# A change to a kernel

A Trainium2 kernel in raw Bass. Each change is traced through the code before it is run; then its result is given, and at the end why.

## The inputs

From the reference program:

~~~python
kernel_name = 'mk_gps_d2_gnn_r32_a1f4c3'
~~~

The reference program's inputs, by name, type and shape:

~~~text
x: float32 [3125, 256]
src: int32 [53125]
dst: int32 [53125]
L0_gnn_eps_down: float32 []
L0_gnn_W1_down: float32 [256, 64]
L0_gnn_lng_down: float32 [64]
L0_gnn_lnb_down: float32 [64]
L0_gnn_W2_down: float32 [64, 256]
L0_gnn_eps_up: float32 []
L0_gnn_W1_up: float32 [256, 64]
L0_gnn_lng_up: float32 [64]
L0_gnn_lnb_up: float32 [64]
L0_gnn_W2_up: float32 [64, 256]
L0_gnn_ln1_g: float32 [256]
L0_gnn_ln1_b: float32 [256]
L0_gnn_ln2_g: float32 [256]
L0_gnn_ln2_b: float32 [256]
L0_gnn_dir_emb: float32 [2, 256]
L0_mix_Wqkv: float32 [768, 256]
L0_mix_ln1_g: float32 [256]
L0_mix_ln1_b: float32 [256]
L0_mix_W1: float32 [256, 256]
L0_mix_b1: float32 [256]
L0_mix_W2: float32 [256, 256]
L0_mix_b2: float32 [256]
L0_mix_ln2_g: float32 [256]
L0_mix_ln2_b: float32 [256]
L0_ffn_gamma: float32 [256]
L0_ffn_beta: float32 [256]
L0_ffn_Wr: float32 [256, 8]
L0_ffn_br: float32 [8]
L0_ffn_W1: float32 [8, 256, 512]
L0_ffn_b1: float32 [8, 512]
L0_ffn_W2: float32 [8, 512, 256]
L0_ffn_b2: float32 [8, 256]
L1_gnn_W1: float32 [256, 256]
L1_gnn_b1: float32 [256]
L1_gnn_W2: float32 [256, 256]
L1_gnn_att_src: float32 [256]
L1_gnn_att_dst: float32 [256]
L1_gnn_b2: float32 [256]
L1_mix_Wq: float32 [256, 256]
L1_mix_Wkv: float32 [512, 256]
L1_mix_Wproj: float32 [256, 256]
L1_mix_bproj: float32 [256]
L1_ffn_gate_w: float32 [256, 16]
L1_ffn_gate_b: float32 [16]
L1_ffn_w1: float32 [16, 256, 512]
L1_ffn_w2: float32 [16, 256, 512]
L1_ffn_w3: float32 [16, 512, 256]
~~~

## The kernel

This version passes the check below. Parts that the changes do not touch are left out, as marked.

~~~python
from contextlib import ExitStack
import concourse.bass as bass
from concourse import mybir
F32 = mybir.dt.float32
BF16 = mybir.dt.bfloat16
F16 = mybir.dt.float16
I32 = mybir.dt.int32
ALU = mybir.AluOpType
ACT = mybir.ActivationFunctionType
AX = mybir.AxisListType
NODES = 3125
EDGES = 53125
C = 256
KC = C // 128
ROWS = 125
TILES = NODES // ROWS
GROUP = 5
GROUPS = TILES // GROUP
# ... lines 19 to 26 left out
CH = 128
# ... lines 28 to 31 left out
CHUNK_ROWS = 512
DMA_ROWS = 112
START = 1
# ... lines 35 to 37 left out
def rows_dma(eng, out, in_, sem):
    eng.dma_start(out[0:DMA_ROWS], in_[0:DMA_ROWS]).then_inc(sem, 16)
    eng.dma_start(out[DMA_ROWS:ROWS], in_[DMA_ROWS:ROWS]).then_inc(sem, 16)
class Memory:
    def __init__(self, nc, stack, stage):
        self.nc, self.stack, self.stage = nc, stack, stage
# ... lines 44 to 46 left out
    def sb(self, name, shape, dt=F32):
        return self.stack.enter_context(self.nc.sbuf_tensor(f"{self.stage}_{name}", list(shape), dt))
    def ps(self, name, shape=(128, 512), dt=F32):
        return self.stack.enter_context(self.nc.psum_tensor(f"{self.stage}_{name}", list(shape), dt))
    def sem(self, name, start=START):
        self.sems.append(self.nc.alloc_semaphore(f"{self.stage}_{name}"))
        self.starts.append(start)
        return self.sems[-1]
    def block(self):
        for sem, start in zip(self.sems, self.starts):
            if start:
                self.nc.gpsimd.sem_inc(sem, start)
        self.nc.all_engine_barrier()
        return self.stack.enter_context(self.nc.Block())
# ... lines 61 to 79 left out
        last = nc.vector.scalar_tensor_tensor(out(u), out(u), rstd[:, u:u + 1], shift, ALU.mult, ALU.add)
    return last
def split3(dve, nc, whole, rest, parts):
    nc.vector.tensor_copy(parts[0], whole)
    dve.drain()
    nc.vector.tensor_tensor(rest, whole, parts[0], ALU.subtract)
    dve.drain()
    nc.vector.tensor_copy(parts[1], rest)
    dve.drain()
    return nc.vector.tensor_tensor(parts[2], rest, parts[1], ALU.subtract)
def transpose_group(nc, K, rows, banks):
    for k in range(KC):
        for u in range(GROUP):
            out = banks[k][:, u * ROWS:(u + 1) * ROWS] if u < 4 else banks[2][:, k * ROWS:(k + 1) * ROWS]
            last = nc.tensor.transpose(out, rows[:, u, k * 128:(k + 1) * 128], K.ident_f[0:ROWS, 0:ROWS])
    return last
def copy_transposed(nc, dst, banks, fn=ACT.Copy, bias=None):
    for k in range(KC):
        more = {} if bias is None else {"bias": bias[:, k:k + 1]}
        nc.scalar.activation(dst[:, k, 0:4 * ROWS], banks[k][:, 0:4 * ROWS], fn, **more)
        last = nc.scalar.activation(dst[:, k, 4 * ROWS:GROWS], banks[2][:, k * ROWS:(k + 1) * ROWS], fn, **more)
    return last
def matmul_group(nc, banks, block, weight, xt):
    for lo, hi in SPLIT:
        out = banks[block][:, 0:4 * ROWS] if lo == 0 else banks[2][:, block * ROWS:(block + 1) * ROWS]
        for k in range(KC):
            last = nc.tensor.matmul(out, weight(k), xt[:, k, lo:hi], start=(k == 0), stop=(k == KC - 1))
# ... lines 107 to 110 left out
def two_by_two(eng, count, body):
    with eng.Fori(0, count // 2) as i:
        body(i * 2, 0, i)
        body(i * 2 + 1, 1, i)
    body(count - 1, 0, count // 2)
# ... lines 116 to 122 left out
def after_first(eng, body):
    with eng.Fori(0, GROUPS // 2) as i:
        body(i * 2 + 1, 1)
        body(i * 2 + 2, 0)
def constants(nc, K):
    with ExitStack() as st:
        m = Memory(nc, st, "const")
        zeroed = m.sem("zeroed")
        block = m.block()
        @block.gpsimd
        def _(pool):
            nc.gpsimd.memset(K.zeros[:], 0.0)
            nc.gpsimd.memset(K.ones[:], 1.0)
            nc.gpsimd.memset(K.ident_f[:], 0.0)
            nc.gpsimd.memset(K.ident_b[:], 0.0).then_inc(zeroed, 1)
            pool.wait_ge(zeroed, 1 + START)
            for ident in (K.ident_f, K.ident_b):
                nc.gpsimd.affine_select(out=ident[:], in_=ident[:], compare_op=ALU.not_equal, fill=1.0,
                                        base=0, pattern=[[-1, 128]], channel_multiplier=1)
            nc.gpsimd.iota(K.number_f[:], [[1, 128]], base=0, channel_multiplier=0,
# ... lines 143 to 149 stand in the diff
        wkv = m.sb("wkv", (128, KC, 2 * C))
        wq = m.sb("wq", (128, KC, C))
        stats, mv = m.sb("stats", (ROWS, GROUP, 6)), m.sb("mv", (ROWS, GROUP, 2))
        var_eps, std, rstd = (m.sb(n, (ROWS, GROUP)) for n in ("var_eps", "std", "rstd"))
# ... lines 154 to 158 left out
        y_rest = m.sb("y_rest", (ROWS, GROUP, y_width))
        ps_t = [m.ps(f"ps_t{i}") for i in range(3)]
# ... lines 161 to 163 left out
        ps_acc = [acc[:, h * 129:(h + 1) * 129] for h in range(KC)]
        w_in, var_ready, std_ready, xn_ready, xn_saved = (
            m.sem(n) for n in ("w_in", "var_ready", "std_ready", "xn_ready", "xn_saved"))
        t_done, xt_ready, y_done, y_used, kv_done, kv_read, kv_exp, key_ready, key_used = (
# ... lines 168 to 180 stand in the diff
            nc.vector.memset(K.kv[:], 0.0)
# ... lines 182 to 187 stand in the diff
                dve.wait_ge(std_ready, g + 1 + START)
                nc.vector.reciprocal(rstd[:], std[:])
                dve.drain()
                dve.wait_ge(t_done, g + START)
# ... lines 192 to 196 left out
            def group(g, b, then):
                for u in range(GROUP):
                    t = g * GROUP + u
                    dve.wait_ge(y_done, t + 1 + START)
                    y = ps_y[u % 2][0:ROWS, 0:y_width]
                    if y_scale is None:
                        nc.vector.tensor_scalar(K.Y[:, t, 0:y_width], y, 0.0, None, ALU.add).then_inc(y_used, 1)
                    else:
                        nc.vector.tensor_scalar(K.Y[:, t, 0:y_width], y, y_scale[:, bass.ds(t, 1)], None,
# ... lines 206 to 212 left out
                tiles = bass.ds(g * GROUP, GROUP)
                split3(dve, nc, K.Y[:, tiles, 0:y_width], y_rest[:],
                       [K.Yp[:, tiles, i * y_width:(i + 1) * y_width] for i in range(3)])
                dve.wait_ge(q_read, g + 2 + START)
                for h in range(KC):
                    last = nc.vector.scalar_tensor_tensor(K.QT[:, h, bass.ds(g * GROWS, GROWS)],
                                                          e_q[:, h, :], 1.0, r_q[:, h, :], ALU.min, ALU.add)
                last.then_inc(q_used, 1)
            overlapped(dve, GROUPS, (statistics, normalise), group)
# ... lines 222 to 228 left out
        def _(pool):
            with pool.Fori(0, GROUPS) as g:
                pool.wait_ge(xn_ready, g + 1 + START)
                nc.gpsimd.tensor_copy(K.XN[:, bass.ds(g * GROUP, GROUP), :], xn[:]).then_inc(xn_saved, 1)
        @block.scalar
        def _(act):
# ... lines 235 to 237 left out
            def transposed(g, b):
                act.wait_ge(t_done, g + 1 + START)
                copy_transposed(nc, xt[b], ps_t).then_inc(xt_ready, 1)
            def group(g, b, then):
                for u in range(GROUP):
# ... lines 243 to 248 left out
                    nc.scalar.activation(val[:, u % 2, :, 0:128],
                                         ps_kv[u % 2][0:ROWS, C:2 * C].rearrange("p (k f) -> p k f", k=KC),
                                         ACT.Copy).then_inc(kv_exp, 1)
# ... lines 252 to 257 left out
                for dst, fn in ((e_q, ACT.Exp), (r_q, ACT.Relu)):
                    last = copy_transposed(nc, dst, ps_t, fn)
# ... lines 260 to 262 left out
        def _(pe):
# ... lines 264 to 272 left out
            def transposes(g, b):
                pe.wait_ge(xn_ready, g + 1 + START)
                pe.wait_ge(q_read, g + START)
                transpose_group(nc, K, xn, ps_t).then_inc(t_done, 1)
# ... lines 277 to 304 left out
def mix_tail_l0(nc, K, D):
    with ExitStack() as st:
# ... lines 307 to 317 left out
        ps_t = [m.ps(f"ps_t{i}") for i in range(3)]
        ps_a = [m.ps(f"ps_a{i}") for i in range(2)]
        ps_o = [m.ps(f"ps_o{i}") for i in range(2)]
        w_in, qt_ready, a_done, a_used = (m.sem(n) for n in ("w_in", "qt_ready", "a_done", "a_used"))
        var_ready, std_ready = ([m.sem(n + str(i)) for i in range(2)] for n in ("var_ready", "std_ready"))
        x1_ready, t_done, x1t_ready, h_done, ht_ready, o_done, o_used = (
            m.sem(n) for n in ("x1_ready", "t_done", "x1t_ready", "h_done", "ht_ready", "o_done", "o_used"))
        block = m.block()
        @block.sync
        def _(sp):
            sp.dma_start(w1[:], D["L0_mix_W1"].rearrange("(k p) o -> p k o", p=128)).then_inc(w_in, 16)
            sp.dma_start(w2[:], D["L0_mix_W2"].rearrange("(k p) o -> p k o", p=128)).then_inc(w_in, 16)
            sp.dma_start(b1[:], D["L0_mix_b1"]).then_inc(w_in, 16)
            for n, name in enumerate(("ln1_g", "ln1_b", "ln2_g", "ln2_b", "b2")):
                sp.dma_start(vec[:, n, :], D["L0_mix_" + name].partition_broadcast(ROWS)).then_inc(w_in, 16)
            sp.wait_ge(w_in, 8 * 16 + START)
        @block.gpsimd
        def _(pool):
            def copy(g, b):
                pool.wait_ge(a_done, (g - 1) * GROUP + START)
                nc.gpsimd.tensor_copy(qt[b][:], K.QT[:, :, bass.ds(g * GROWS, GROWS)]).then_inc(qt_ready, 1)
            after_first(pool, copy)
# ... lines 340 to 383 left out
        def _(act):
# ... lines 385 to 387 left out
            def mlp(g, b, then):
                act.wait_ge(t_done, g + 1 + START)
                copy_transposed(nc, x1t, ps_t).then_inc(x1t_ready, 1)
                then(0)
                act.wait_ge(h_done, g + 1 + START)
                copy_transposed(nc, ht, ps_t, ACT.Gelu, b1).then_inc(ht_ready, 1)
                root(g, 1)
            act.wait_ge(w_in, 8 * 16 + START)
            overlapped(act, GROUPS, (lambda g, b: root(g, 0),), mlp)
        @block.tensor
        def _(pe):
            def attention(g, b, lo, hi):
# ... lines 400 to 404 left out
                for u in range(lo, hi):
# ... lines 406 to 412 left out
            def mlp(g, b, then):
# ... lines 414 to 416 left out
                transpose_group(nc, K, x1[b], ps_t).then_inc(t_done, 1)
                then(1)
                pe.wait_ge(x1t_ready, g + 1 + START)
                for h in range(KC):
                    last = matmul_group(nc, ps_t, h, lambda k: w1[:, k, h * 128:(h + 1) * 128], x1t)
# ... lines 422 to 431 left out
            overlapped(pe, GROUPS, (lambda g, b: attention(g, b, 0, 2), lambda g, b: attention(g, b, 2, GROUP)), mlp)
def build_adjacency(nc, K, D):
    with ExitStack() as st:
        m = Memory(nc, st, "adj")
# ... lines 436 to 461 left out
        more_s = [m.sb(f"more_s{i}", (CH, ROWS), BF16) for i in range(2)]
        more_k = [m.sb(f"more_k{i}", (CH, TILES * WIN), BF16) for i in range(2)]
        key_here = [m.sb(f"key_here{i}", (CH, FIXED)) for i in range(2)]
# ... lines 465 to 473 stand in the diff
                               "stored", "tile_used"))
        block = m.block()
        @block.sync
        def _(sp):
# ... lines 478 to 484 stand in the diff
                         adj[b][:].rearrange("p t d -> p (t d)"), stored)
                sp.wait_ge(t_read, t + 1 + START)
                rows_dma(sp, K.adj_t[bass.ds(t, 1)].rearrange("t p n -> (t p) n"), adj_t[b][:], stored)
                sp.wait_ge(stored, t * 64 + 64 + START)
# ... lines 489 to 495 stand in the diff
                           allow_small_or_imprecise_dtypes=True)
            nc.gpsimd.iota(win_first[:], [[WIN, WINS]], base=0, channel_multiplier=0,
                           allow_small_or_imprecise_dtypes=True)
            nc.gpsimd.iota(win_key[:], [[WIN * TILES, WINS]], base=0, channel_multiplier=0,
                           allow_small_or_imprecise_dtypes=True)
            nc.gpsimd.iota(chunk_no[:], [[1, 4]], base=0, channel_multiplier=4,
                           allow_small_or_imprecise_dtypes=True).then_inc(made, 1)
            pool.wait_ge(span_ready, 1 + START)
# ... lines 504 to 509 stand in the diff
            dve.wait_ge(e_in, 48 + START)
            v.tensor_copy(src_f[:], src_i[:])
            v.tensor_copy(dst_f[:], dst_i[:])
# ... lines 513 to 528 left out
            v.tensor_reduce(least[:], dst_rows[:], AX.X, ALU.min)
            v.tensor_reduce(most[:], dst_rows[:], AX.X, ALU.max)
            dve.wait_ge(made, 1 + START)
# ... lines 532 to 543 left out
            last.then_inc(span_ready, 1)
            dve.wait_ge(spread, 1 + START)
            v.tensor_reduce(ends[:], span_all[0:1].rearrange("p a q w -> p a w q"), AX.X, ALU.max)
# ... lines 547 to 554 left out
            v.tensor_reduce(most_chunks[:], row[:, 1, :], AX.X, ALU.max)
# ... lines 556 to 558 left out
            v.tensor_copy(table[:, WINS:WINS + 1], most_chunks[:]).then_inc(table_ready, 1)
            dve.wait_ge(table_ready, 1 + START)
            more = dve.value_load(table[:, WINS:WINS + 1], min_val=1, max_val=MORE_MAX)
            def tile(t, b, i):
                for w in range(WPT):
                    win, half = t * WPT + w, (b * WPT + w) % 2
                    first = dve.value_load(table[:, bass.ds(win, 1)], min_val=0, max_val=CHUNKS)
                    with dve.Fori(0, more) as n:
                        dve.wait_ge(more_used[half], (i * WPT + (b * WPT + w) // 2) * more + n + 1 + START)
                        v.tensor_scalar(more_s[half][:], K.number_row[:, 0:ROWS],
                                        low_all[:, bass.ds(first + n + FIXED, 1)], None, ALU.is_equal)
                        v.tensor_scalar(more_k[half][:], key_row[:], win_key[:, bass.ds(win, 1)],
                                        key_all[:, bass.ds(first + n + FIXED, 1)], ALU.add,
                                        ALU.is_equal).then_inc(more_ready[half], 1)
                    dve.wait_ge(win_done, win + 1 + START)
                    v.tensor_scalar(key_here[half][:], key_all[:, bass.ds(first, FIXED)],
                                    win_key[:, bass.ds(win, 1)], None, ALU.subtract).then_inc(keyed, 1)
                    v.tensor_tensor(one_s[half][:], K.number_row[:, None, 0:ROWS].to_broadcast((CH, FIXED, ROWS)),
                                    low_all[:, bass.ds(first, FIXED)][:, :, None].to_broadcast((CH, FIXED, ROWS)),
# ... lines 578 to 582 left out
            two_by_two(dve, TILES, tile)
        @block.scalar
        def _(act):
            def tile(t, b, i):
                for w in range(WPT):
# ... lines 588 to 590 left out
                        act.wait_ge(tile_used, t + 1 + START)
                    for bank, (a, z) in enumerate(((0, 20), (20, 25))):
                        last = nc.scalar.activation(
                            adj[b][:, a:z, w * WIN:(w + 1) * WIN],
# ... lines 595 to 607 stand in the diff
            pe.nop().then_inc(win_done, 2)
            pe.nop().then_inc(more_used[0], 1)
            pe.nop().then_inc(more_used[1], 1)
            pe.wait_ge(table_ready, 1 + START)
# ... lines 612 to 617 left out
            def tile(t, b, i):
                for w in range(WPT):
# ... lines 620 to 626 left out
                        pe.wait_ge(more_ready[half], (i * WPT + (b * WPT + w) // 2) * more + n + 1 + START)
                        add(ps_w[w % 2], more_s[half][:], more_k[half][:], False, False).then_inc(more_used[half], 1)
                    for j in range(1, FIXED - 1):
                        fixed(j, False, False)
# ... lines 631 to 640 stand in the diff
        rows_dma(sp, buffers[c], source[bass.ds(t, 1)].rearrange("t p n -> (t p) n"), arrived[c])
    for t in range(4):
        load(t, t)
    with sp.Fori(1, TILES // 4) as j:
        for c in range(4):
            sp.wait_ge(used, j * 4 + (c - 3) + START)
            load(j * 4 + c, c)
    sp.wait_ge(used, TILES - 4 + START)
    load(TILES - 1, (TILES - 1) % 4)
    for c in range(4):
        sp.wait_ge(arrived[c], (TILES + 3 - c) // 4 * 32 + START)
def four_by_four(eng, body):
    with eng.Fori(0, TILES // 4) as j:
# ... lines 654 to 689 stand in the diff
        m = Memory(nc, st, "up")
        adj_t = [m.sb(f"adj_t{i}", (ROWS, NODES), BF16) for i in range(4)]
        agg_t = m.sb("agg_t", (128, NODES))
        ps = [m.ps(f"ps{i}") for i in range(7)]
        arrived = [m.sem(f"in{i}") for i in range(4)]
        used, summed, moved, turned = m.sem("used"), m.sem("summed"), m.sem("moved"), m.sem("turned")
        block = m.block()
        @block.sync
        def _(sp):
            load_tiles(sp, adj_t, K.adj_t, arrived, used)
        @block.tensor
        def _(pe):
            for i, (a, z) in enumerate(cuts):
                zero_bank(nc, K, ps[i], z - a, start=True)
            def tile(t, b, i):
                pe.wait_ge(arrived[b], (i + 1) * 32 + START)
                for half in range(2):
                    for n, (a, z) in enumerate(cuts):
                        last = nc.tensor.matmul(ps[n][:, 0:z - a], K.Yp[:, t, half * 128:half * 128 + 128],
                                                adj_t[b][:, a:z], start=False, stop=False)
                last.then_inc(used, 1)
            four_by_four(pe, tile)
# ... lines 712 to 720 left out
        def _(act):
            act.wait_ge(summed, 1 + START)
            for i, (a, z) in enumerate(cuts):
                nc.scalar.activation(agg_t[:, a:z], ps[i][:, 0:z - a], ACT.Copy).then_inc(moved, 1)
        @block.vector
        def _(dve):
            dve.wait_ge(turned, 1 + START)
            for i in range(7):
                n = min(4, TILES - 4 * i)
                nc.vector.tensor_reduce(K.AGG[:, 4 * i:4 * i + n, :],
                                        ps[i][0:ROWS, 0:n * 128].rearrange("p (t i f) -> p t f i", i=2, f=64),
                                        AX.X, ALU.add)
def gin_tail(nc, K, stage, D, way, base, out):
    first = way == "down"
    with ExitStack() as st:
        m = Memory(nc, st, stage)
        w2 = m.sb("w2", (64, C))
        wy = m.sb("wy", (128, KC, 64))
# ... lines 739 to 750 left out
        ps_t = [m.ps(f"ps_t{i}") for i in range(3)]
# ... lines 752 to 754 left out
        w_in, hid_ready, h_done, hid_moved, o_done, o_used = (
            m.sem(n) for n in ("w_in", "hid_ready", "h_done", "hid_moved", "o_done", "o_used"))
        var_ready, std_ready = ([m.sem(n + str(i)) for i in range(2)] for n in ("var_ready", "std_ready"))
        row_ready, t_done, xt_ready, y_done, y_used = (
            m.sem(n) for n in ("row_ready", "t_done", "xt_ready", "y_done", "y_used"))
        base_ready, row_saved = m.sem("base_ready"), m.sem("row_saved")
        block = m.block()
        loads = 8 if first else 7
        @block.gpsimd
        def _(pool):
            pool.wait_ge(w_in, loads * 16 + START)
            def tile(g, b, i):
                tiles = bass.ds(g * GROUP, GROUP)
                pool.wait_ge(o_used, (g if b == 0 else g - 1) * 3 + START)
                nc.gpsimd.tensor_tensor(base_d[b][:], base[:, tiles, :],
                                        direction[:].unsqueeze(1).broadcast_to([ROWS, GROUP, C]),
                                        ALU.add).then_inc(base_ready, 1)
                if first:
                    pool.wait_ge(row_ready, g + 1 + START)
                    nc.gpsimd.tensor_copy(out[:, tiles, :], row[:]).then_inc(row_saved, 1)
            two_by_two(pool, GROUPS, tile)
        @block.sync
        def _(sp):
# ... lines 778 to 786 left out
            if first:
                sp.dma_start(wy[:], D[g + "W1_up"].rearrange("(k p) o -> p k o", p=128)).then_inc(w_in, 16)
            sp.wait_ge(w_in, loads * 16 + START)
        @block.vector
        def _(dve):
# ... lines 792 to 809 left out
            def group(g, b, then):
                tiles = bass.ds(g * GROUP, GROUP)
                if first:
                    dve.wait_ge(t_done, g + START)
# ... lines 814 to 818 left out
                for k, (lo, hi) in enumerate(PAIRS):
                    dve.wait_ge(o_done, g * 3 + k + 1 + START)
                    v.tensor_tensor(row[:, lo:hi, :],
                                    ps_o[k % 2][0:ROWS, 0:(hi - lo) * C].rearrange("p (u c) -> p u c", c=C),
                                    base_d[b][:, lo:hi, :], ALU.add).then_inc(o_used, 1)
# ... lines 824 to 842 left out
        def _(act):
            def hidden(g, b):
# ... lines 845 to 848 left out
                nc.scalar.activation(hid_t[:, 500:625], ps_h[1][0:64, 0:125], ACT.Copy).then_inc(hid_moved, 1)
            def group(g, b, then):
# ... lines 851 to 854 left out
                if first:
                    act.wait_ge(t_done, g + 1 + START)
                    copy_transposed(nc, xt, ps_t).then_inc(xt_ready, 1)
# ... lines 858 to 860 left out
        def _(pe):
# ... lines 862 to 869 left out
            def group(g, b, then):
# ... lines 871 to 879 left out
                else:
                    pe.wait_ge(row_ready, g + 1 + START)
                    pe.wait_ge(xt_ready, g + START)
                    transpose_group(nc, K, row, ps_t).then_inc(t_done, 1)
# ... lines 884 to 895 left out
        self.layer = layer
# ... lines 897 to 900 left out
def route(nc, K, D, X):
    E, L0 = X.n, X.layer == 0
    names = ("L0_ffn_Wr", "L0_ffn_br") if L0 else ("L1_ffn_gate_w", "L1_ffn_gate_b")
    with ExitStack() as st:
# ... lines 905 to 936 left out
        ps_t = [m.ps(f"ps_t{i}") for i in range(3)]
        ps_l, ps_p, ps_s, ps_r = m.ps("ps_l"), m.ps("ps_p"), m.ps("ps_s"), m.ps("ps_r")
        w_in, var_ready, std_ready, row_ready, saved, t_done, xt_ready, l_done, l_used, gap_ready, grown_ready = (
            m.sem(n) for n in ("w_in", "var_ready", "std_ready", "row_ready", "saved", "t_done", "xt_ready",
                               "l_done", "l_used", "gap_ready", "grown_ready"))
        picks_ready, counted, made, filled, hot_ready, hot_used, rows_found = (
            m.sem(n) for n in ("picks_ready", "counted", "made", "filled", "hot_ready", "hot_used", "rows_found"))
        block = m.block()
# ... lines 945 to 947 left out
        def _(sp):
# ... lines 949 to 959 left out
            sp.wait_ge(saved, GROUPS * 32 + START)
            sp.wait_ge(w_in, loads * 16 + START)
        @block.gpsimd
        def _(pool):
            nc.gpsimd.memset(below[:], 1.0).then_inc(filled, 1)
            pool.wait_ge(filled, 1 + START)
            nc.gpsimd.affine_select(out=below[:], in_=below[:], compare_op=ALU.is_gt, fill=0.0,
                                    base=0, pattern=[[1, ROWS]], channel_multiplier=-1)
            nc.gpsimd.iota(tile_no[:], [[128, X.slot_tiles]], base=0, channel_multiplier=0,
                           allow_small_or_imprecise_dtypes=True)
            nc.gpsimd.iota(node[:], [[ROWS, TILES]], base=0, channel_multiplier=1,
                           allow_small_or_imprecise_dtypes=True).then_inc(made, 1)
        @block.vector
        def _(dve):
# ... lines 974 to 984 left out
            dve.wait_ge(made, 1 + START)
            def prepare(g, b):
                r = row[b]
                if not isinstance(g, int):
                    dve.wait_ge(t_done, (g - 1) + START)
# ... lines 990 to 1090 left out
        def _(act):
# ... lines 1092 to 1094 left out
            def group(g, b, then):
                if L0:
                    then(0)
                act.wait_ge(t_done, g + 1 + START)
                copy_transposed(nc, xt, ps_t).then_inc(xt_ready, 1)
# ... lines 1100 to 1104 left out
        def _(pe):
            pe.wait_ge(w_in, loads * 16 + START)
            def group(g, b, i):
                pe.wait_ge(row_ready, g + 1 + START)
                pe.wait_ge(xt_ready, g + START)
                transpose_group(nc, K, row[b], ps_t).then_inc(t_done, 1)
# ... lines 1111 to 1138 left out
def experts(nc, K, D, X):
    L0, H = X.layer == 0, X.hidden
    HB = H // 128
    with ExitStack() as st:
        m = Memory(nc, st, f"experts{X.layer}")
        idx = [m.sb(f"idx{i}", (128, 1), I32) for i in range(2)]
        rows = [m.sb(f"rows{i}", (128, C)) for i in range(2)]
# ... lines 1146 to 1154 left out
        ps_t = m.ps("ps_t")
# ... lines 1156 to 1164 left out
        block = m.block()
# ... lines 1166 to 1204 left out
        def _(pool):
            def gather(t, b, i):
                pool.wait_ge(rows_used, t + START)
                nc.gpsimd.tensor_copy(idx[b][:], K.slot_row[:, bass.ds(t, 1)]).then_inc(idx_ready, 1)
                pool.wait_ge(idx_ready, t + 1 + START)
                carry(pool, m)
                nc.gpsimd.indirect_dma_start(
                    out=rows[b][:], out_offset=None, in_=K.rows_dram.rearrange("t p c -> (t p) c"),
                    in_offset=bass.IndirectOffsetOnAxis(ap=idx[b][:, 0:1], axis=0)).then_inc(rows_in[b], 16)
            two_by_two(pool, X.slot_tiles, gather)
        @block.tensor
        def _(pe):
# ... lines 1217 to 1241 left out
            def down(t, b, i):
# ... lines 1243 to 1267 left out
        def _(act):
            def move(t, b, i):
                act.wait_ge(rows_used, t + 2 + START)
                nc.scalar.activation(xt[b][:].rearrange("p k s -> p (k s)"), ps_t[:, 0:C], ACT.Copy).then_inc(xt_ready, 1)
# ... lines 1272 to 1283 left out
            def store(t, b, i):
                act.wait_ge(out_ready, t + 2 + START)
                act.dma_start(K.slot_out[bass.ds(t * 128, 128), :], out[b][:]).then_inc(stored[b], 16)
# ... lines 1287 to 1322 left out
def combine(nc, K, X, result):
    with ExitStack() as st:
# ... lines 1325 to 1329 left out
        block = m.block()
        @block.gpsimd
        def _(pool):
            def group(g, b, i):
                pool.wait_ge(added, (g if b == 0 else g - 1) + START)
                nc.gpsimd.tensor_copy(slot_g[b][:], K.slot[:, bass.ds(g * (GROUP * 2), GROUP * 2)]).then_inc(copied, 1)
                pool.wait_ge(copied, g + 1 + START)
                carry(pool, m)
                for n in range(GROUP * 2):
                    nc.gpsimd.indirect_dma_start(
                        out=got[b][:, n, :], out_offset=None, in_=K.slot_out[0:X.slot_tiles * 128, :],
                        in_offset=bass.IndirectOffsetOnAxis(ap=slot_g[b][:, n:n + 1], axis=0)).then_inc(gathered[b], 16)
            two_by_two(pool, GROUPS, group)
# ... lines 1343 to 1357 left out
        def _(sp):
            if result is not None:
                view = result.rearrange("(t p) c -> p t c", p=ROWS)
                with sp.Fori(0, GROUPS) as g:
                    sp.wait_ge(added, g + 1 + START)
                    tiles = bass.ds(g * GROUP, GROUP)
                    for a, z in ((0, DMA_ROWS), (DMA_ROWS, ROWS)):
                        sp.dma_start(view[a:z, tiles, :], K.X[a:z, tiles, :]).then_inc(stored, 16)
                sp.wait_ge(stored, GROUPS * 32 + START)
def degree_scale(nc, K):
    with ExitStack() as st:
# ... lines 1369 to 1371 left out
        block = m.block()
        @block.vector
        def _(dve):
            nc.vector.tensor_scalar(deg[:], K.DEG[:], 1.0, None, ALU.add).then_inc(ready, 1)
            dve.wait_ge(rooted, 1 + START)
            nc.vector.reciprocal(K.DINV[:], K.DINV[:])
        @block.scalar
        def _(act):
            act.wait_ge(ready, 1 + START)
            nc.scalar.activation(K.DINV[:], deg[:], ACT.Sqrt).then_inc(rooted, 1)
def mix_tail_l1(nc, K, D):
    with ExitStack() as st:
# ... lines 1384 to 1390 left out
        ps_t = [m.ps(f"ps_t{i}") for i in range(3)]
        ps_a = [m.ps(f"ps_a{i}") for i in range(2)]
        ps_o = [m.ps(f"ps_o{i}") for i in range(2)]
        w_in, qt_ready, a_done, a_used, att_ready, t_done, att_t_ready, o_done, o_used = (
            m.sem(n) for n in ("w_in", "qt_ready", "a_done", "a_used", "att_ready", "t_done", "att_t_ready",
                               "o_done", "o_used"))
        block = m.block()
        @block.sync
        def _(sp):
            sp.dma_start(w[:], D["L1_mix_Wproj"].rearrange("(k p) o -> p k o", p=128)).then_inc(w_in, 16)
            sp.dma_start(bias[:], D["L1_mix_bproj"].partition_broadcast(ROWS)).then_inc(w_in, 16)
            sp.wait_ge(w_in, 32 + START)
        @block.gpsimd
        def _(pool):
            def copy(g, b):
                pool.wait_ge(a_done, (g - 1) * GROUP + START)
                nc.gpsimd.tensor_copy(qt[b][:], K.QT[:, :, bass.ds(g * GROWS, GROWS)]).then_inc(qt_ready, 1)
            after_first(pool, copy)
        @block.vector
        def _(dve):
            dve.wait_ge(w_in, 32 + START)
            def attention(g, b):
                dve.wait_ge(t_done, g + START)
# ... lines 1414 to 1442 left out
        def _(act):
            with act.Fori(0, GROUPS) as g:
                act.wait_ge(t_done, g + 1 + START)
                copy_transposed(nc, att_t, ps_t).then_inc(att_t_ready, 1)
        @block.tensor
        def _(pe):
# ... lines 1449 to 1463 left out
            def project(g, b, then):
                pe.wait_ge(att_ready, g + 1 + START)
                pe.wait_ge(att_t_ready, g + START)
                transpose_group(nc, K, att, ps_t).then_inc(t_done, 1)
# ... lines 1468 to 1477 left out
def gcn(nc, K, D):
    with ExitStack() as st:
        m = Memory(nc, st, "gcn")
        adj = [m.sb(f"adj{i}", (ROWS, TILES * ROWS), BF16) for i in range(4)]
# ... lines 1482 to 1485 left out
        arrived = [m.sem(f"in{i}") for i in range(4)]
        b_in, done, used = m.sem("b_in"), m.sem("done"), m.sem("used")
        block = m.block()
        @block.sync
        def _(sp):
            sp.dma_start(bias[:], D["L1_gnn_b1"].partition_broadcast(ROWS)).then_inc(b_in, 16)
            load_tiles(sp, adj, K.adj, arrived, done)
        @block.tensor
        def _(pe):
            def tile(t, c, j):
                b = c % 2
                pe.wait_ge(arrived[c], (j + 1) * 32 + START)
                pe.wait_ge(used, (t if c == 0 else t - 1) + START)
                for s in range(TILES):
                    w = adj[c][:, s * ROWS:(s + 1) * ROWS]
                    nc.tensor.matmul(ps_a[b][0:ROWS, :], w, K.Yp[:, s, 0:512], start=(s == 0), stop=(s == TILES - 1))
                    last = nc.tensor.matmul(ps_b[b][0:ROWS, 0:C], w, K.Yp[:, s, 512:768],
                                            start=(s == 0), stop=(s == TILES - 1))
                last.then_inc(done, 1)
            four_by_four(pe, tile)
        @block.vector
        def _(dve):
            dve.wait_ge(b_in, 16 + START)
            def tile(t, b, i):
                dve.wait_ge(done, t + 1 + START)
                nc.vector.tensor_tensor(acc[:], ps_a[b][0:ROWS, 0:C], K.Y[:, t, :], ALU.add)
                dve.drain()
                nc.vector.tensor_tensor(acc[:], acc[:], ps_a[b][0:ROWS, C:2 * C], ALU.add)
                dve.drain()
                nc.vector.tensor_tensor(acc[:], acc[:], ps_b[b][0:ROWS, 0:C], ALU.add).then_inc(used, 1)
                dve.drain()
                nc.vector.scalar_tensor_tensor(acc[:], acc[:], K.DINV[:, bass.ds(t, 1)], bias[:], ALU.mult, ALU.add)
                dve.drain()
                nc.vector.tensor_scalar(K.XN[:, t, :], acc[:], 0.0, None, ALU.max)
                dve.drain()
            two_by_two(dve, TILES, tile)
def gat_project(nc, K, D):
    with ExitStack() as st:
# ... lines 1524 to 1531 left out
        ps_t = [m.ps(f"ps_t{i}") for i in range(3)]
        ps_y = [m.ps(f"ps_y{i}") for i in range(2)]
        w_in, row_ready, t_done, xt_ready, y_done, y_used, src_ready, turned, line_ready, line_out, spread = (
            m.sem(n) for n in ("w_in", "row_ready", "t_done", "xt_ready", "y_done", "y_used", "src_ready",
                               "turned", "line_ready", "line_out", "spread"))
        block = m.block()
        @block.sync
        def _(sp):
            sp.dma_start(w[:], D["L1_gnn_W2"].rearrange("(k p) o -> p k o", p=128)).then_inc(w_in, 16)
            sp.dma_start(vec[:, 0, :], D["L1_gnn_att_src"].partition_broadcast(ROWS)).then_inc(w_in, 16)
            sp.dma_start(vec[:, 1, :], D["L1_gnn_att_dst"].partition_broadcast(ROWS)).then_inc(w_in, 16)
            sp.wait_ge(w_in, 48 + START)
            sp.wait_ge(line_ready, 1 + START)
            sp.dma_start(K.src_line, line[:]).then_inc(line_out, 16)
            sp.wait_ge(line_out, 16 + START)
            sp.dma_start(K.SRC[:], K.src_line.rearrange("t p -> (t p)").partition_broadcast(ROWS)).then_inc(spread, 16)
            sp.wait_ge(spread, 16 + START)
        @block.gpsimd
        def _(pool):
            def copy(g, b):
                pool.wait_ge(t_done, (g - 1) + START)
                nc.gpsimd.tensor_copy(row[b][:], K.XN[:, bass.ds(g * GROUP, GROUP), :]).then_inc(row_ready, 1)
            after_first(pool, copy)
        @block.scalar
        def _(act):
            with act.Fori(0, GROUPS) as g:
                act.wait_ge(t_done, g + 1 + START)
                copy_transposed(nc, xt, ps_t).then_inc(xt_ready, 1)
        @block.vector
        def _(dve):
# ... lines 1562 to 1580 left out
            nc.vector.tensor_copy(line[:], ps_t[0][0:TILES, 0:ROWS]).then_inc(line_ready, 1)
        @block.tensor
        def _(pe):
            pe.wait_ge(w_in, 48 + START)
            def group(g, b):
                rows = row[b]
                if isinstance(g, int):
                    rows = K.XN
# ... lines 1589 to 1591 left out
                transpose_group(nc, K, rows, ps_t).then_inc(t_done, 1)
# ... lines 1593 to 1603 left out
            nc.tensor.transpose(ps_t[0][0:TILES, 0:ROWS], at_src[:], K.ident_f[0:ROWS, 0:ROWS]).then_inc(turned, 1)
def gat(nc, K, D):
    quads = [(a, min(a + 4, TILES)) for a in range(0, TILES, 4)]
    NQ = len(quads)
    with ExitStack() as st:
# ... lines 1609 to 1617 left out
        ps_t = [m.ps(f"ps_t{i}") for i in range(4)]
        ps_o = [m.ps(f"ps_o{i}") for i in range(2)]
        arrived = [m.sem(f"in{i}") for i in range(4)]
        b_in, scored, first_exp, exped, weighed, t_done, t_read, o_done, o_used = (
            m.sem(n) for n in ("b_in", "scored", "first_exp", "exped", "weighed", "t_done",
                               "t_read", "o_done", "o_used"))
        block = m.block()
# ... lines 1625 to 1628 left out
        def _(sp):
            sp.dma_start(bias[:], D["L1_gnn_b2"].partition_broadcast(ROWS)).then_inc(b_in, 16)
            load_tiles(sp, cnt, K.adj_t, arrived, weighed)
        @block.vector
        def _(dve):
            v = nc.vector
            def own_loop(t, b, c, use):
                dve.wait_ge(arrived[c], use * 32 + START)
# ... lines 1637 to 1723 left out
        def _(act):
            def exponentials(t, b):
                act.wait_ge(scored, t + 1 + START)
                if not isinstance(t, int) or t >= 2:
                    act.wait_ge(t_done, (t - 1) * NQ + START)
# ... lines 1729 to 1732 left out
            def move(t):
                for n, (a, z) in enumerate(quads):
                    act.wait_ge(t_done, t * NQ + n + 1 + START)
                    nc.scalar.activation(prob_t[:, a * ROWS:z * ROWS], ps_t[n % 4][0:ROWS, 0:(z - a) * ROWS],
                                         ACT.Copy).then_inc(t_read, 1)
# ... lines 1738 to 1749 left out
        def _(pe):
            def tile(t, b, i):
                pe.wait_ge(weighed, t + 1 + START)
                for n, (a, z) in enumerate(quads):
                    pe.wait_ge(t_read, t * NQ + max(n - 3, 0) + START)
                    for s in range(a, z):
                        last = nc.tensor.transpose(ps_t[n % 4][0:ROWS, (s - a) * ROWS:(s - a + 1) * ROWS],
                                                   prob[b][:, s * ROWS:(s + 1) * ROWS], K.ident_f[0:ROWS, 0:ROWS])
                    last.then_inc(t_done, 1)
                pe.wait_ge(o_used, (t if b == 0 else t - 1) + START)
                for n, (a, z) in enumerate(quads):
                    pe.wait_ge(t_read, t * NQ + n + 1 + START)
# ... lines 1762 to 1765 left out
            two_by_two(pe, TILES, tile)
class Kept:
    pass
def program(nc, D, result):
    X0, X1 = Experts(0), Experts(1)
    slots = 128 * max(X0.slot_tiles, X1.slot_tiles)
    K = Kept()
    K.adj = nc.dram_tensor("adjacency", (TILES, ROWS, TILES * ROWS), BF16).ap()
    K.adj_t = nc.dram_tensor("adjacency_t", (TILES, ROWS, NODES), BF16).ap()
    K.rows_dram = nc.dram_tensor("expert_rows", (TILES, ROWS, C), F32).ap()
    K.slot_out = nc.dram_tensor("slot_out", (slots, C), F32).ap()
    K.src_line = nc.dram_tensor("src_line", (TILES, ROWS), F32).ap()
    with ExitStack() as all_:
        def sb(stack, name, shape, dt=F32):
            return stack.enter_context(nc.sbuf_tensor(name, list(shape), dt))
        K.X = sb(all_, "X", (ROWS, TILES, C))
        K.ident_f, K.ident_b = sb(all_, "ident_f", (128, 128)), sb(all_, "ident_b", (128, 128), BF16)
        K.number_row, K.number_f = sb(all_, "number_row", (128, 128), F16), sb(all_, "number_f", (128, 128))
        K.zeros, K.ones = sb(all_, "zeros", (1, 512)), sb(all_, "ones", (128, 128))
        K.DEG, K.DINV, K.AT_DST = (sb(all_, n, (ROWS, TILES)) for n in ("DEG", "DINV", "AT_DST"))
        K.slot, K.gate = sb(all_, "slot", (ROWS, TILES * 2), I32), sb(all_, "gate", (ROWS, TILES, 2))
        K.slot_row = sb(all_, "slot_row", (128, slots // 128), I32)
# ... lines 1788 to 1802 stand in the diff
        route(nc, K, D, X0)
        experts(nc, K, D, X0)
        combine(nc, K, X0, None)
        with ExitStack() as layer:
            K.XN, K.Y = sb(layer, "XN1", (ROWS, TILES, C)), sb(layer, "Y1", (ROWS, TILES, C))
            with ExitStack() as early:
                K.QT = sb(early, "QT1", (128, KC, NODES))
                K.Yp = sb(early, "Yp1", (ROWS, TILES, 3 * C), BF16)
                degree_scale(nc, K)
                front(nc, K, "front1", D["L1_gnn_W1"], C, D["L1_mix_Wkv"], D["L1_mix_Wq"], K.DINV)
                mix_tail_l1(nc, K, D)
                gcn(nc, K, D)
            K.SRC = sb(layer, "SRC", (ROWS, NODES))
            gat_project(nc, K, D)
            gat(nc, K, D)
        route(nc, K, D, X1)
        experts(nc, K, D, X1)
        combine(nc, K, X1, result)
def lay_out(inputs):
# ... lines 1822 to 1824 left out
    a["L0_mix_Wq"] = np.ascontiguousarray(wqkv[:C].T)
    a["L0_mix_Wkv"] = np.ascontiguousarray(wqkv[C:].T)
# ... lines 1827 to 1833 left out
    for name, e in (("src", src), ("dst", dst)):
        cols = np.full(CHUNKS_PAD * CH, NODES, np.int32)
        cols[:EDGES] = e
        a[name + "_cols"] = np.ascontiguousarray(cols.reshape(CHUNKS_PAD, CH).T)
    rows = np.full(CHUNK_ROWS * CH, NODES, np.int32)
    rows[:EDGES] = dst
    a["dst_rows"] = rows.reshape(128, 4 * CH)
    return a
def kernel(**inputs):
# ... lines 1843 to 1847 left out
    D = {k[3:]: nc.dram_tensor(k, v.shape, mybir.dt.from_np(v.dtype), kind="ExternalInput").ap()
         for k, v in arrays.items()}
    out = nc.dram_tensor("out", (NODES, C), F32, kind="ExternalOutput").ap()
# ... lines 1851 to 1853 left out
~~~

## The check

Each version is built for the chip and then run in the instruction-level simulator with its race detector on. The run must end, and the outputs must be finite and agree with the reference within bounds. A version can fail by a data race, a semaphore race, a deadlock, NaN or inf, wrong values, a read of memory that it has not written, or a refusal by the build. The simulator fills memory that was never written with NaN and refuses most reads of bytes that still belong to an earlier tile.

## Change 1, to the kernel above

~~~diff
--- before.py
+++ after.py
@@ -143,7 +143,7 @@
                            allow_small_or_imprecise_dtypes=True)
             nc.gpsimd.iota(K.number_row[:], [[1, 128]], base=0, channel_multiplier=0,
                            allow_small_or_imprecise_dtypes=True)
-def front(nc, K, stage, w_y, y_width, w_kv, w_q, y_scale):
+def front(nc, K, stage, w_y, y_width, w_kv, w_q, y_scale, x_from=None):
     with ExitStack() as st:
         m = Memory(nc, st, stage)
         wy = m.sb("wy", (128, KC, y_width))
@@ -168,13 +168,28 @@
             m.sem(n) for n in ("t_done", "xt_ready", "y_done", "y_used", "kv_done", "kv_read", "kv_exp",
                                "key_ready", "key_used"))
         q_done, q_read, q_used, sum_done = m.sem("q_done"), m.sem("q_read"), m.sem("q_used"), m.sem("sum_done")
+        x_in = [m.sem(f"x_in{i}") for i in range(2)]
         block = m.block()
         @block.sync
         def _(sp):
+            def rows(g):
+                if x_from is not None:
+                    lo = g * GROUP
+                    if g >= 2:
+                        sp.wait_ge(x_in[g % 2], g // 2 * 32 + START)
+                    rows_dma(sp, K.X[:, lo:lo + GROUP, :],
+                             x_from[lo * ROWS:(lo + GROUP) * ROWS].rearrange("(t p) c -> p t c", p=ROWS), x_in[g % 2])
+            rows(0)
+            sp.dma_start(wy[:], w_y.rearrange("(k p) o -> p k o", p=128)).then_inc(w_in, 16)
             sp.dma_start(wkv[:], w_kv.rearrange("(k p) o -> p k o", p=128)).then_inc(w_in, 16)
+            rows(1)
             sp.dma_start(wq[:], w_q.rearrange("(k p) o -> p k o", p=128)).then_inc(w_in, 16)
-            sp.dma_start(wy[:], w_y.rearrange("(k p) o -> p k o", p=128)).then_inc(w_in, 16)
+            for g in range(2, GROUPS):
+                rows(g)
             sp.wait_ge(w_in, 48 + START)
+            if x_from is not None:
+                sp.wait_ge(x_in[0], 96 + START)
+                sp.wait_ge(x_in[1], 64 + START)
         @block.vector
         def _(dve):
             nc.vector.memset(val[:], 1.0)
@@ -182,6 +197,8 @@
             if y_width == 64:
                 nc.vector.memset(K.Yp[:, :, 192:193], 1.0)
             def statistics(g, b):
+                if x_from is not None:
+                    dve.wait_ge(x_in[b], (g - b) * 16 + 32 + START)
                 layer_norm_stats(dve, nc, lambda u: K.X[:, g * GROUP + u, :], stats, mv, var_eps,
                                  GROUP).then_inc(var_ready, 1)
             def normalise(g, b):
@@ -465,9 +482,15 @@
         adj = [m.sb(f"tile{i}", (ROWS, TILES, ROWS), BF16) for i in range(2)]
         adj_t = [m.sb(f"tile_t{i}", (ROWS, NODES), BF16) for i in range(2)]
         ps_w = [[m.ps(f"ps_w{i}{j}") for j in range(2)] for i in range(2)]
-        ps_t = [m.ps(f"ps_t{i}", (128, 1024), BF16) for i in range(4)]
-        x_in, e_in, made, span_ready, spread, table_ready = (
-            m.sem(n) for n in ("x_in", "e_in", "made", "span_ready", "spread", "table_ready"))
+        ps_t = [m.ps(f"ps_t{i}", (128, 1024), BF16) for i in range(3)]
+        ps_d = m.ps("ps_d")
+        parts = [m.sb(f"parts{i}", (ROWS, 193)) for i in range(2)]
+        two_parts = m.sb("two_parts", (ROWS, 64))
+        e_in, made, span_ready, spread, table_ready = (
+            m.sem(n) for n in ("e_in", "made", "span_ready", "spread", "table_ready"))
+        first_read, down_done, parts_ready, half_summed = (
+            m.sem(n) for n in ("first_read", "down_done", "parts_ready", "half_summed"))
+        parts_free = m.sem("parts_free", start=2)
         more_ready, more_used = ([m.sem(n + str(i)) for i in range(2)] for n in ("more_ready", "more_used"))
         keyed, one_ready, win_done, win_read, t_done, t_read, stored, tile_used = (
             m.sem(n) for n in ("keyed", "one_ready", "win_done", "win_read", "t_done", "t_read",
@@ -478,7 +501,6 @@
             sp.dma_start(src_i[:], D["src_cols"]).then_inc(e_in, 16)
             sp.dma_start(dst_i[:], D["dst_cols"]).then_inc(e_in, 16)
             sp.dma_start(dst_rows_i[:], D["dst_rows"]).then_inc(e_in, 16)
-            rows_dma(sp, K.X, D["x"].rearrange("(t p) c -> p t c", p=ROWS), x_in)
             def store(t, b, i):
                 sp.wait_ge(win_read, t * WPT + WPT + START)
                 rows_dma(sp, K.adj[bass.ds(t, 1)].rearrange("t p n -> (t p) n"),
@@ -489,7 +511,6 @@
                 sp.nop().then_inc(tile_used, 1)
             sp.nop().then_inc(tile_used, 2)
             two_by_two(sp, TILES, store)
-            sp.wait_ge(x_in, 32 + START)
         @block.gpsimd
         def _(pool):
             nc.gpsimd.iota(key_row[:], [[1, TILES], [TILES, WIN]], base=0, channel_multiplier=0,
@@ -504,6 +525,15 @@
             nc.gpsimd.partition_all_reduce(span_all[:].rearrange("p a q w -> p (a q w)"),
                                            span[:].rearrange("p a q w -> p (a q w)"), 128,
                                            bass.bass_isa.ReduceOp.max).then_inc(spread, 1)
+            def sums(t, b, i):
+                pool.wait_ge(parts_ready, t + 1 + START)
+                pool.wait_ge(parts_free, t + 2)
+                nc.gpsimd.tensor_tensor(two_parts[:], parts[b][:, 0:64], parts[b][:, 64:128],
+                                        ALU.add).then_inc(half_summed, 1)
+                pool.wait_ge(half_summed, t + 1 + START)
+                nc.gpsimd.tensor_tensor(K.AGG[:, t, :], two_parts[:], parts[b][:, 128:192], ALU.add)
+                nc.gpsimd.tensor_copy(K.DEG[:, bass.ds(t, 1)], parts[b][:, 192:193]).then_inc(parts_free, 1)
+            two_by_two(pool, TILES, sums)
         @block.vector
         def _(dve):
             v = nc.vector
@@ -595,13 +625,18 @@
                             ps_w[w % 2][bank][0:ROWS, 0:(z - a) * WIN].rearrange("p (s d) -> p s d", d=WIN),
                             ACT.Copy)
                     last.then_inc(win_read, 1)
-                act.wait_ge(t_done, t + 1 + START)
-                for n in range(4):
-                    z = min((n + 1) * 8, TILES) - n * 8
+                act.wait_ge(t_done, t * 2 + 1 + START)
+                for n in range(3):
                     last = nc.scalar.activation(
-                        adj_t[b][:, n * 8 * ROWS:(n * 8 + z) * ROWS].rearrange("p (u s) -> p u s", s=ROWS),
-                        ps_t[n][0:ROWS, 0:z * 128].rearrange("p (u s) -> p u s", s=128)[:, :, 0:ROWS], ACT.Copy)
-                last.then_inc(t_read, 1)
+                        adj_t[b][:, n * 8 * ROWS:(n + 1) * 8 * ROWS].rearrange("p (u s) -> p u s", s=ROWS),
+                        ps_t[n][0:ROWS, 0:8 * 128].rearrange("p (u s) -> p u s", s=128)[:, :, 0:ROWS], ACT.Copy)
+                    if n == 0:
+                        last.then_inc(first_read, 1)
+                act.wait_ge(down_done, t + 1 + START)
+                act.wait_ge(parts_free, t + 1)
+                nc.scalar.activation(parts[b][:], ps_d[0:ROWS, 0:193], ACT.Copy).then_inc(parts_ready, 1)
+                act.wait_ge(t_done, t * 2 + 2 + START)
+                nc.scalar.activation(adj_t[b][:, 24 * ROWS:NODES], ps_t[0][0:ROWS, 0:ROWS], ACT.Copy).then_inc(t_read, 1)
             two_by_two(act, TILES, tile)
         @block.tensor
         def _(pe):
@@ -631,10 +666,18 @@
                     fixed(FIXED - 1, False, True).then_inc(win_done, 1)
                 pe.wait_ge(win_read, t * WPT + WPT + START)
                 pe.wait_ge(t_read, t + START)
-                for s in range(TILES):
+                for s in range(24):
                     last = nc.tensor.transpose(ps_t[s // 8][0:ROWS, (s % 8) * 128:(s % 8) * 128 + ROWS],
                                                adj[b][:, s, :], K.ident_b[0:ROWS, 0:ROWS])
                 last.then_inc(t_done, 1)
+                pe.wait_ge(parts_ready, t + START)
+                for s in range(TILES):
+                    last = nc.tensor.matmul(ps_d[0:ROWS, 0:193], adj[b][:, s, :], K.Yp[:, s, 0:193],
+                                            start=(s == 0), stop=(s == TILES - 1))
+                last.then_inc(down_done, 1)
+                pe.wait_ge(first_read, t + 1 + START)
+                nc.tensor.transpose(ps_t[0][0:ROWS, 0:ROWS], adj[b][:, 24, :],
+                                    K.ident_b[0:ROWS, 0:ROWS]).then_inc(t_done, 1)
             two_by_two(pe, TILES, tile)
 def load_tiles(sp, buffers, source, arrived, used):
     def load(t, c):
@@ -654,36 +697,6 @@
         for c in range(4):
             body(j * 4 + c, c, j)
     body(TILES - 1, 0, TILES // 4)
-def gin_down(nc, K):
-    with ExitStack() as st:
-        m = Memory(nc, st, "down")
-        adj = [m.sb(f"adj{i}", (ROWS, TILES * ROWS), BF16) for i in range(4)]
-        ps = [m.ps(f"ps{i}") for i in range(2)]
-        arrived = [m.sem(f"in{i}") for i in range(4)]
-        adj_used, done, used = m.sem("adj_used"), m.sem("done"), m.sem("used")
-        block = m.block()
-        @block.sync
-        def _(sp):
-            load_tiles(sp, adj, K.adj, arrived, done)
-        @block.tensor
-        def _(pe):
-            def tile(t, c, j):
-                b = c % 2
-                pe.wait_ge(arrived[c], (j + 1) * 32 + START)
-                pe.wait_ge(used, (t if c == 0 else t - 1) + START)
-                for s in range(TILES):
-                    last = nc.tensor.matmul(ps[b][0:ROWS, 0:193], adj[c][:, s * ROWS:(s + 1) * ROWS],
-                                            K.Yp[:, s, 0:193], start=(s == 0), stop=(s == TILES - 1))
-                last.then_inc(done, 1)
-            four_by_four(pe, tile)
-        @block.vector
-        def _(dve):
-            def tile(t, b, i):
-                dve.wait_ge(done, t + 1 + START)
-                nc.vector.tensor_reduce(K.AGG[:, t, :], ps[b][0:ROWS, 0:192].rearrange("p (i f) -> p f i", i=3),
-                                        AX.X, ALU.add)
-                nc.vector.tensor_copy(K.DEG[:, bass.ds(t, 1)], ps[b][0:ROWS, 192:193]).then_inc(used, 1)
-            two_by_two(dve, TILES, tile)
 def gin_up(nc, K):
     cuts = [(a, min(a + 500, NODES)) for a in range(0, NODES, 500)]
     with ExitStack() as st:
@@ -1788,15 +1801,15 @@
         K.owner, K.fresh = sb(all_, "owner", (1, 128), I32), sb(all_, "fresh", (1, 128), I32)
         K.kv = sb(all_, "kv", (128, KC, KVW))
         constants(nc, K)
-        build_adjacency(nc, K, D)
         with ExitStack() as layer:
-            K.XN, K.X1 = sb(layer, "XN0", (ROWS, TILES, C)), sb(layer, "X1", (ROWS, TILES, C))
+            K.XN = sb(layer, "XN0", (ROWS, TILES, C))
             K.QT = sb(layer, "QT0", (128, KC, NODES))
             K.Y, K.AGG = sb(layer, "Y0", (ROWS, TILES, 64)), sb(layer, "AGG", (ROWS, TILES, 64))
             K.Yp = sb(layer, "Yp0", (ROWS, TILES, 256), BF16)
-            front(nc, K, "front0", D["L0_gnn_W1_down"], 64, D["L0_mix_Wkv"], D["L0_mix_Wq"], None)
+            front(nc, K, "front0", D["L0_gnn_W1_down"], 64, D["L0_mix_Wkv"], D["L0_mix_Wq"], None, D["x"])
+            build_adjacency(nc, K, D)
+            K.X1 = sb(layer, "X1", (ROWS, TILES, C))
             mix_tail_l0(nc, K, D)
-            gin_down(nc, K)
             gin_tail(nc, K, "gin_down", D, "down", K.XN, K.X1)
             gin_up(nc, K)
             gin_tail(nc, K, "gin_up", D, "up", K.X1, None)
~~~

### Trace

1. The hunks in order.
 - `front` gains `x_from=None`.
 - Its sync queue gains `x_in[0..1]` and `rows(g)`, which loads K.X in five groups. The load of `wy` moves ahead of `wkv`.
 - `statistics` gains a wait on `x_in[b]`.
 - `build_adjacency`: `ps_t` goes from 4 to 3 banks. `ps_d`, `parts` x2, `two_parts` and semaphores `first_read`, `down_done`, `parts_ready`, `half_summed` and `parts_free` (start 2) are new. The old `x_in` goes.
 - Its sync queue loses the K.X load and that load's wait.
 - GpSimd gains `sums`, which writes K.AGG and K.DEG.
 - ScalarE copies three `ps_t` banks, then `ps_d`, then tile 24 from `ps_t[0]`.
 - TensorE does 24 transposes, 25 matmuls into `ps_d`, then the last transpose.
 - `gin_down` is removed.
 - `program`: front0 runs first, then the adjacency; X1 is allocated after that.

2. K.X load counts. Each `rows_dma` adds 32. Groups 0, 2, 4 bring `x_in[0]` to 33, 65, 97; groups 1, 3 bring `x_in[1]` to 33, 65. The reader waits for `(g - b) * 16 + 32 + START`: g=0 gives 33, g=1 (b=1) 33, g=2 65, g=3 65, g=4 97. All match, provided b is g mod 2; `overlapped` is left out, but `two_by_two` and `after_first` pass b that way.

3. Could increments of a later group meet an earlier wait? The Trainium skill's DMA page warns that two DMAs in flight on one semaphore can fill each other's count. Group 2 is issued after `sp.wait_ge(x_in[0], 33)`, group 3 after `x_in[1]` at 33, group 4 after `x_in[0]` at 65. Only the two halves of one group are in flight per semaphore, and the reader waits for both. The closing waits 97 and 65 equal the totals.

4. Shapes: `x_from[lo*125:(lo+5)*125]` viewed as p t c is [125, 5, 256], equal to `K.X[:, lo:lo+5, :]`. The partitions split as 0:112 and 112:125 on both sides. For front1, `x_from` is None and no wait on `x_in` is built. `w_in` still totals 48 and sync waits for 48. The other engines' waits on it are in left-out lines, so only the full total can be confirmed.

5. Who reads K.X earlier? `constants` does not, and the printed lines of the adjacency use it only in the removed load. `mix_tail_l0` comes after front0. Nothing moved ahead of its writer.

6. PSUM in the adjacency: `ps_w` 4 banks, `ps_t` 3 x 1024 bf16 = 3 banks, `ps_d` 512 fp32 = 1 bank. That is 8 of 8, as before (4 + 4).

7. TensorE and ScalarE over `ps_t`. Tile 0: TensorE waits `t_read` >= 1 (start), transposes s=0..23 into banks 0..2, `t_done` becomes 2. ScalarE waits `t*2+1+START` = 2, copies bank 0, `first_read` 2, then banks 1 and 2. TensorE waits `first_read` >= 2 before rewriting bank 0; that read has completed. `t_done` becomes 3, ScalarE waits 3, copies columns 3000:3125, `t_read` 2. Tile 1: TensorE waits `t_read` >= 2, then counts 4 and 5 against waits of 4 and 5. Tile 24: waits 50 and 51, increments reach 50 and 51. Does the last transpose collide with ScalarE reading banks 1 and 2? They are different banks, and collisions are per bank and quadrant.

8. The 2-byte transpose has 125 outputs, an odd count. The page on PSUM says the half-word after the last element is zeroed: column 125 of a 128-wide slot, or column 125 of `ps_t[0]` for tile 24, whose slot 0 was already copied. Reads take 0:125 only. Coverage: 3 x 1000 + 125 = 3125 columns of `adj_t`.

9. `ps_d`. TensorE waits `parts_ready` >= t + 1, meaning t copies out. At t=0 the start value serves; at t=1 the copy of tile 0 must be done. ScalarE waits `down_done` >= t + 2 after s=24. The group opens with `start=(s == 0)`, and no other group shares the bank. Output 193 fp32 fits one bank; both operands are bf16 with 125 partitions.

10. Are the operands the same as in `gin_down`? That code loaded K.adj row t as [125, 3125] and sliced s*125; `adj[b][:, s, :]` is what the store writes there as p (t d). K.Yp columns 0:192 come from `split3` for all 25 tiles and column 192 from the memset to 1.0, both in front0, now earlier.

11. `adj[b]` lifetime. TensorE reads it after `win_read` t*WPT+WPT+1. ScalarE rewrites it in tile t+2 only after `tile_used` t+2+1+START, with start 1 + 2. That needs t+1 stores finished, so store t is done. Store t waits `t_read` t+2, which follows the last transpose; the matmuls precede it in TensorE order. The same chain covers `adj_t[b]`.

12. `parts` and `parts_free`. `block()` adds 2. ScalarE waits t+1: t=0 needs 1, t=1 needs 2, t=2 needs 3, which is the first GpSimd release, and that tile reuses `parts[0]`. At t=24 it needs 25, so 23 releases, tiles 0..22; tile 22 held `parts[0]`. GpSimd waits t+2: t=0 needs 2, t=1 needs 3, its own release of tile 0. That orders the rewrite of `two_parts` after the second add read it. Does the release on `tensor_copy` also cover the AGG add before it? The GpSimd page has each core finish its share of an instruction before starting the next, and the release waits for all cores.

13. The first add's result is read by the second. `pool.wait_ge(half_summed, t + 1 + START)` stands between. GpSimd touches only SBUF here: `parts`, `two_parts`, AGG, DEG. The sum (a+b)+c uses columns 0:64, 64:128, 128:192, the same three parts as the removed reduce over i=3. DEG takes column 192.

14. Deadlock? In tile t, TensorE waits for ScalarE's `first_read`, given right after `t_done` 2t+2. ScalarE waits for `down_done`, given by TensorE before it waits for `first_read`. GpSimd needs only `parts_ready`, and starts `sums` after the reduce that gives `spread`. No cycle appears. Sync needs `win_read` and `t_read` only.

15. Removed waits. `gin_down` used K.adj from DRAM; `gcn` still does, after every store's `stored` wait. AGG and DEG are now written before `mix_tail_l0`, much of which is left out. Its printed lines touch QT and its own buffers, and nothing printed there rewrites AGG.

16. Space during the adjacency. X 25600, XN 25600, QT 25000, Y and AGG 12800 and Yp 12800 make 101800 bytes, plus several KiB of constants. Printed adjacency buffers include `adj` and `adj_t` 25000, `parts` 1544, `two_parts` 256. Its remaining arrays are partly hidden, so no total can be formed. About 100 KB of the roughly 208 KiB is available, and X1 (25600) is absent at that time.

17. Weighing. No fault was met on the printed lines. The riskiest access is the rewrite of `ps_t[0]` by the last transpose, closed by `pe.wait_ge(first_read, t + 1 + START)`, together with `parts` reuse, closed by `act.wait_ge(parts_free, t + 1)`. What remains uncertain is the hidden SBUF total and `overlapped`. The version is expected to pass.

Verdict before the run: it passes the check (chance of passing: 84 in 100).

### Result

The version passed the check. It also gave the right result on a Trainium2 chip.

## Why change 1 passed

A near version failed with a semaphore race:

~~~text
SemaphoreRace: DVE (I-147) waits for semaphore $119 front0_x_in >= 33, which can be met by SP (I-126) (incremented it to 17), SP (I-127) (incremented it to 33) and also by SP (I-134) (incremented it to 97), SP (I-135) (incremented it to 113): on hardware the wait may pass after either.
~~~

From that version to this one:

~~~diff
--- before.py
+++ after.py
@@ -169,5 +169,5 @@
                                "key_ready", "key_used"))
         q_done, q_read, q_used, sum_done = m.sem("q_done"), m.sem("q_read"), m.sem("q_used"), m.sem("sum_done")
-        x_in = m.sem("x_in")
+        x_in = [m.sem(f"x_in{i}") for i in range(2)]
         block = m.block()
         @block.sync
@@ -176,6 +176,8 @@
                 if x_from is not None:
                     lo = g * GROUP
+                    if g >= 2:
+                        sp.wait_ge(x_in[g % 2], g // 2 * 32 + START)
                     rows_dma(sp, K.X[:, lo:lo + GROUP, :],
-                             x_from[lo * ROWS:(lo + GROUP) * ROWS].rearrange("(t p) c -> p t c", p=ROWS), x_in)
+                             x_from[lo * ROWS:(lo + GROUP) * ROWS].rearrange("(t p) c -> p t c", p=ROWS), x_in[g % 2])
             rows(0)
             sp.dma_start(wy[:], w_y.rearrange("(k p) o -> p k o", p=128)).then_inc(w_in, 16)
@@ -187,5 +189,6 @@
             sp.wait_ge(w_in, 48 + START)
             if x_from is not None:
-                sp.wait_ge(x_in, GROUPS * 32 + START)
+                sp.wait_ge(x_in[0], 96 + START)
+                sp.wait_ge(x_in[1], 64 + START)
         @block.vector
         def _(dve):
@@ -196,5 +199,5 @@
             def statistics(g, b):
                 if x_from is not None:
-                    dve.wait_ge(x_in, g * 32 + 32 + START)
+                    dve.wait_ge(x_in[b], (g - b) * 16 + 32 + START)
                 layer_norm_stats(dve, nc, lambda u: K.X[:, g * GROUP + u, :], stats, mv, var_eps,
                                  GROUP).then_inc(var_ready, 1)
@@ -525,4 +528,5 @@
             def sums(t, b, i):
                 pool.wait_ge(parts_ready, t + 1 + START)
+                pool.wait_ge(parts_free, t + 2)
                 nc.gpsimd.tensor_tensor(two_parts[:], parts[b][:, 0:64], parts[b][:, 64:128],
                                         ALU.add).then_inc(half_summed, 1)
~~~

The likeliest break was the count that releases `statistics` to read K.X.

In the near version all five row groups incremented one `x_in`, with no wait between them, and the Vector engine waited for `g * 32 + 32 + START`, which is 33 for group 0. The message says that this wait can be met by I-126 and I-127 (to 17 and 33) and also by I-134 and I-135 (to 97 and 113). The latter two likely belong to groups 2 and 3. The count 33 therefore did not identify group 0's bytes.

The rule is in both the message and the Trainium skill's DMA page: when DMAs in flight share a semaphore, a later one's engine completions can fill an earlier one's count.

Here the groups alternate between `x_in[0]` and `x_in[1]`. Before reusing one, sync executes `sp.wait_ge(x_in[g % 2], g // 2 * 32 + START)`: 33 before groups 2 and 3, 65 before group 4. At most one group's two DMAs are in flight per semaphore, and each read waits for both. The reader's `(g - b) * 16 + 32 + START` gives 33, 33, 65, 65, 97, equal to the totals after each group. Two semaphores without the sync wait would still leave groups 0, 2 and 4 unordered (not run).

The trace in hindsight. The forecast was right. Step 3 decided it: it asked whether a later group could meet an earlier wait and closed that with the sync waits at 33, 33 and 65. Step 14 has a false statement, harmless: "Sync needs `win_read` and `t_read` only"; the store also waits for `stored` at `t * 64 + 64 + START`, which its own four DMAs raise, so no cycle follows. The same step's "GpSimd needs only `parts_ready`" is also too narrow: `sums` waits for `parts_free` and `half_summed` as well, which GpSimd's own earlier instructions raise, and ScalarE waits for GpSimd through `parts_free`, but only for the release of tile t-2, so again no cycle follows. Step 2's b = g mod 2 rested on the left-out `overlapped`, and step 16 formed no total because arrays are left out. The pass settles that the kernel fits and that the waits match on the simulated run. The chip result was also right.

To carry over. When a change splits one load into several DMAs that are consumed piece by piece, check for each semaphore that the next piece on it starts only after the previous piece's full count has arrived, or after the reader's wait for that count has passed, and that the reader's count equals the total after its own piece.
